# A change to a kernel

A Trainium2 kernel in Tile for eight cores. Each change is traced through the code before it is run; then its result is given, and at the end why.

## The inputs

From the reference program:

~~~python
kernel_name = 'mk_flamingo_gated_d1_seqx_r8_923132'
~~~

The reference program's inputs, by name, type and shape, before any split over the cores:

~~~text
x: bfloat16 [32, 64, 512]
ctx_4096: bfloat16 [32, 64, 512]
mask_1x1xSxS2_ff0: bfloat16 [1, 1, 64, 64]
g_xattn: bfloat16 [1]
g_ffn: bfloat16 [1]
L0_xattn_Wq: bfloat16 [4096, 512]
L0_xattn_Wk: bfloat16 [1024, 512]
L0_xattn_Wv: bfloat16 [1024, 512]
L0_xattn_Wo: bfloat16 [512, 4096]
L0_xattn_q_norm_w: bfloat16 [128]
L0_xattn_k_norm_w: bfloat16 [128]
L0_ffn_gate_w: bfloat16 [16, 512]
L0_ffn_w_gate_up: bfloat16 [16, 256, 512]
L0_ffn_w_down: bfloat16 [16, 512, 128]
L0_ffn_shared_w_gate_up: bfloat16 [1024, 512]
L0_ffn_shared_w_down: bfloat16 [512, 512]
~~~

## The kernel

This version passes the check below.

~~~python
from concourse import mybir
from concourse.masks import make_identity
import concourse.bass as bass
from concourse.libnrt import ArmIdentity
from concourse.kernels.custom_comms.operand import get_peer_info
BF = mybir.dt.bfloat16
F32 = mybir.dt.float32
FH = mybir.dt.float16
ALU = mybir.AluOpType
ACT = mybir.ActivationFunctionType
AX = mybir.AxisListType
PSUM = bass.MemoryType.PSUM
def input_shard_spec():
    C = ("core_a", "core_b", "hbm")
    return {
        "x": (C, None, None),
        "ctx_4096": (C, None, None),
        "L0_xattn_Wq": (C, None),
        "L0_xattn_Wv": (C, None),
        "L0_xattn_Wo": (None, C),
        "L0_ffn_w_gate_up": (C, None, None),
        "L0_ffn_w_down": (C, None, None),
        "L0_ffn_shared_w_gate_up": (C, None),
        "L0_ffn_shared_w_down": (C, None),
    }
def kernel(tc, ins, outs):
    nc = tc.nc
    out = outs[0]
    x, ctx = ins["x"], ins["ctx_4096"]
    Wq, Wk, Wv, Wo = (ins["L0_xattn_" + n] for n in ("Wq", "Wk", "Wv", "Wo"))
    GU, DN = ins["L0_ffn_w_gate_up"], ins["L0_ffn_w_down"]
    SGU, SD, GW = ins["L0_ffn_shared_w_gate_up"], ins["L0_ffn_shared_w_down"], ins["L0_ffn_gate_w"]
    mask = ins["mask_1x1xSxS2_ff0"]
    groups = [list(range(8))]
    NG = 8
    with (
        tc.sbuf_pool(name="per", bufs=1) as per,
        tc.sbuf_pool(name="wk", bufs=2) as wk,
        tc.tile_pool(name="psA", bufs=2, space=PSUM) as psA,
        tc.tile_pool(name="psB", bufs=1, space=PSUM) as psB,
    ):
        early_cm = tc.sbuf_pool(name="early", bufs=1)
        early = early_cm.__enter__()
        ctx_n = early.tile([128, 2, 512], BF, name="ctx_n")
        x_n = per.tile([128, 2, 512], BF, name="x_n")
        wq_n = early.tile([128, 4, 512], BF, name="wq_n")
        wk_n = early.tile([128, 8, 512], BF, name="wk_n")
        wv_n = early.tile([128, 512], BF, name="wv_n")
        wo_n = early.tile([128, 4, 512], BF, name="wo_n")
        gu_n = early.tile([128, 4, 512], BF, name="gu_n")
        dn_n = early.tile([128, 2, 4, 128], BF, name="dn_n")
        sgu_n = early.tile([128, 512], BF, name="sgu_n")
        sd_n = early.tile([64, 512], BF, name="sd_n")
        gw_n = early.tile([16, 512], BF, name="gw_n")
        maskt = per.tile([128, 64], BF, name="maskt")
        nw = per.tile([128, 2], BF, name="nw")
        gts = per.tile([128, 2], BF, name="gts")
        ctx_r = ctx[:, :, :].rearrange("(t b) s d -> (b s) t d", b=2)
        x_r = x[:, :, :].rearrange("(t b) s d -> (b s) t d", b=2)
        wk_r = Wk[:, :].rearrange("(a p) f -> p a f", p=128)
        nc.sync.dma_start(out=wq_n[:], in_=Wq[:, :].rearrange("(a p) f -> p a f", p=128))
        nc.scalar.dma_start(out=ctx_n[:], in_=ctx_r)
        nc.sync.dma_start(out=wk_n[:, 0:4, :], in_=wk_r[:, 0:4, :])
        nc.scalar.dma_start(out=x_n[:], in_=x_r)
        nc.sync.dma_start(out=wk_n[:, 4:8, :], in_=wk_r[:, 4:8, :])
        nc.sync.dma_start(out=wv_n[:], in_=Wv[:, :])
        with nc.allow_non_contiguous_dma(reason="tiny"):
            nc.sync.dma_start(out=nw[:, 0:1], in_=ins["L0_xattn_q_norm_w"][:].unsqueeze(1))
            nc.sync.dma_start(out=nw[:, 1:2], in_=ins["L0_xattn_k_norm_w"][:].unsqueeze(1))
        ET = mybir.EngineType
        order_cm = tc.manual_schedule(engines={ET.PE, ET.Activation, ET.DVE, ET.Pool})
        order_cm.__enter__()
        ident = per.tile([128, 128], BF, name="ident")
        make_identity(nc, ident[:])
        ones1 = per.tile([128, 1], BF, name="ones1")
        nc.vector.memset(ones1[:], 1.0)
        mhalf = per.tile([128, 8], F32, name="mhalf")
        nc.vector.memset(mhalf[:], -0.5)
        identh = per.tile([128, 128], FH, name="identh")
        nc.vector.tensor_copy(out=identh[:], in_=ident[:])
        iota = per.tile([128, 16], F32, name="iota")
        nc.gpsimd.iota(iota[:], [[1, 16]], base=0, channel_multiplier=0, allow_small_or_imprecise_dtypes=True)
        ptz = [per.tile([128, 2, 4, 128], FH, name=f"ptz{i}") for i in range(2)]
        rot = [0]
        inatt = []
        def big(shape, dt, name):
            if inatt:
                return psB.tile(shape, dt, name=name, tag="op", bufs=2)
            rot[0] = (rot[0] + 1) % 6
            if rot[0] < 2:
                return psA.tile(shape, dt, name=name, tag="big")
            if rot[0] < 4:
                return psB.tile(shape, dt, name=name, tag="op", bufs=2)
            return psB.tile(shape, dt, name=name, tag=("sp", "pt")[rot[0] - 4])
        def evac(out_ap, in_ap, eng):
            if eng == "v":
                return nc.vector.tensor_copy(out=out_ap, in_=in_ap)
            return nc.scalar.copy(out=out_ap, in_=in_ap)
        def tr4(dst, src, eng, dt=BF, rows=128):
            ps = big([128, 4, rows], dt, "ps_tr")
            for kb in range(4):
                nc.tensor.transpose(ps[:, kb, :], src[:, kb * 128:(kb + 1) * 128], (ident if dt == BF else identh)[0:rows, 0:rows])
            return evac(dst, ps[:], eng)
        def tr8(T, col, srcs, eng, dt=BF):
            ps = big([128, 2, 4, 128], dt, "ps_tr")
            for a in range(2):
                for kb in range(4):
                    nc.tensor.transpose(ps[:, a, kb, :], srcs[a][:, kb * 128:(kb + 1) * 128], (ident if dt == BF else identh)[:])
            return evac(T[:, :, col:col + 256].rearrange("p k (a f) -> p a k f", f=128), ps[:], eng)
        wq_t = [early.tile([128, 4, 256], BF, name=f"wq_t{h}") for h in range(2)]
        wo_t = [early.tile([128, 2, 512], BF, name=f"wo_t{h}") for h in range(2)]
        wv_t = early.tile([128, 4, 128], BF, name="wv_t")
        gu_t = per.tile([128, 4, 512], BF, name="gu_t")
        m_t = per.tile([128, 1792], BF, name="m_t")
        wq_all = [per.tile([128, 8, 4, 256], BF, name=f"wq_all{h}") for h in range(2)]
        wo_all = [per.tile([128, 8, 2, 512], BF, name=f"wo_all{h}") for h in range(2)]
        wkT = early.tile([128, 4, 1024], BF, name="wkT")
        wvT = early.tile([128, 8, 4, 128], BF, name="wvT")
        ctxT = early.tile([128, 4, 256], BF, name="ctxT")
        xT = per.tile([128, 4, 256], FH, name="xT")
        gT = per.tile([128, 4, 16], BF, name="gT")
        def gather(cc, dst, src, sem):
            return cc.remote_dma_broadcast_einops(dst, src, remote_sem=sem, repeat="R p f -> S p R f")
        def prep_wq(h):
            for a in range(2):
                g = tr4(wq_t[h][:, :, a * 128:(a + 1) * 128], wq_n[:, 2 * h + a, :], "vs"[a])
            return g
        def prep_wo(h):
            for j in range(2):
                ps = big([128, 4, 128], BF, "ps_wo")
                for a in range(4):
                    nc.tensor.transpose(ps[:, a, :], wo_n[:, a, (2 * h + j) * 128:(2 * h + j + 1) * 128], ident[:])
                evac(wo_t[h][:, j, :], ps[:].rearrange("p a f -> p (a f)"), "vs"[j])
        def after(load, dep):
            tc.add_manual_dep(load.ins, dep.ins.name, mybir.DependencyInfo(mybir.DependencyClass.Sync, mybir.DependencyReason.DATA), reason="dma queue order")
        cc_cm = tc.collective(replica_groups=groups, shared_outs=[wq_all[0][:], wq_all[1][:], wo_all[0][:], wo_all[1][:], wvT[:]], sems=5)
        cc = cc_cm.__enter__()
        def send(i, dst, src):
            inc = gather(cc, dst, src, cc.sems[i])
            cc.wait_inc(cc.sems[i], inc, acquire=[dst])
        def send_wq(h):
            send((0, 2)[h], wq_all[h][:].rearrange("p r k f -> p r (k f)"), wq_t[h][:].rearrange("p k f -> p (k f)"))
        def send_wo(h):
            send(3 + h, wo_all[h][:].rearrange("p r h f -> p r (h f)"), wo_t[h][:].rearrange("p h f -> p (h f)"))
        prep_wq(0)
        send_wq(0)
        gate0 = prep_wq(1)
        d = nc.sync.dma_start(out=wo_n[:], in_=Wo[:, :].rearrange("(a p) f -> p a f", p=128))
        after(d, gate0)
        mask2 = mask[:, :, :, :].rearrange("a b q k -> (a b q) k")
        for h in range(2):
            d = nc.sync.dma_start(out=maskt[h * 64:h * 64 + 64, :], in_=mask2)
            after(d, gate0)
        with nc.allow_non_contiguous_dma(reason="tiny"):
            for g, n in enumerate(("g_xattn", "g_ffn")):
                d = nc.sync.dma_start(out=gts[:, g:g + 1], in_=ins[n][:].unsqueeze(0).broadcast_to([128, 1]))
                after(d, gate0)
        for i in range(2):
            nc.gpsimd.memset(ptz[i][:], 0.0)
        def ln_stats(src):
            st = wk.tile([128, 6], F32, name="st")
            mv = wk.tile([128, 2], F32, name="mv")
            rs = wk.tile([128, 1], F32, name="rs")
            nc.vector.bn_stats(out=st[:], in_=src)
            nc.vector.bn_aggr(out=mv[:], in_=st[:])
            nc.vector.tensor_scalar(out=rs[:], in0=mv[:, 1:2], scalar1=1e-5, scalar2=None, op0=ALU.add)
            nc.gpsimd.tensor_tensor(out=rs[:], in0=rs[:], in1=mhalf[:, 0:1], op=ALU.pow)
            return mv, rs
        def ln_apply(src, dst, mvrs):
            mv, rs = mvrs
            nc.vector.tensor_scalar(out=dst, in0=src, scalar1=mv[:, 0:1], scalar2=rs[:], op0=ALU.subtract, op1=ALU.mult)
        def ln_lo(src, hi_part, mvrs, lo):
            mv, rs = mvrs
            f = wk.tile([128, 512], F32, name="lnf")
            nb = wk.tile([128, 1], F32, name="nb")
            nc.vector.tensor_scalar(out=nb[:], in0=mv[:, 0:1], scalar1=rs[:], scalar2=-1.0, op0=ALU.mult, op1=ALU.mult)
            nc.scalar.activation(out=f[:], in_=src, func=ACT.Identity, scale=rs[:], bias=nb[:])
            nc.gpsimd.tensor_tensor(out=lo, in0=f[:], in1=hi_part, op=ALU.subtract)
        xh = per.tile([128, 2, 512], FH, name="xh")
        wqk = per.tile([128, 1], F32, name="wqk")
        kT = per.tile([128, 8, 256], FH, name="kT")
        v_sb = per.tile([128, 2, 1024], FH, name="v_sb")
        kh = early.tile([128, 2, 1024], FH, name="kh")
        ksq = early.tile([128, 512], F32, name="ksq")
        kss = early.tile([128, 2, 8], F32, name="kss")
        kps = {}
        def k_mm(half, t):
            hs = slice(half * 512, half * 512 + 512)
            kp = psB.tile([128, 512], F32, name="kp", tag=f"acc{t}")
            for kb in range(4):
                nc.tensor.matmul(kp[:], ctxT[:, kb, t * 128:(t + 1) * 128], wkT[:, kb, hs], start=kb == 0, stop=kb == 3)
            kps[half, t] = kp
        def k_sq(half, t):
            kp = kps[half, t]
            for g in range(4):
                nc.scalar.activation(out=ksq[:, g * 128:(g + 1) * 128], in_=kp[:, g * 128:(g + 1) * 128], func=ACT.Square, accum_out=kss[:, t, half * 4 + g:half * 4 + g + 1])
            gs = slice(half * 4, half * 4 + 4)
            nc.vector.tensor_scalar(out=kss[:, t, gs], in0=kss[:, t, gs], scalar1=1.0 / 128, scalar2=1e-5, op0=ALU.mult, op1=ALU.add)
            nc.gpsimd.tensor_tensor(out=kss[:, t, gs], in0=kss[:, t, gs], in1=mhalf[:, 0:4], op=ALU.pow)
        def k_norm(half, t):
            hs = slice(half * 512, half * 512 + 512)
            gs = slice(half * 4, half * 4 + 4)
            return nc.vector.tensor_tensor(
                out=kh[:, t, hs].rearrange("p (g f) -> p g f", f=128),
                in0=kps[half, t][:].rearrange("p (g f) -> p g f", f=128),
                in1=kss[:, t, gs].unsqueeze(2).broadcast_to([128, 4, 128]), op=ALU.mult)
        def k_tr(half, t, name="ps_k"):
            gs = slice(half * 4, half * 4 + 4)
            ps = big([128, 4, 128], FH, name)
            for g in range(4):
                nc.tensor.transpose(ps[:, g, :], kh[:, t, (half * 4 + g) * 128:(half * 4 + g + 1) * 128], identh[:])
            nc.vector.tensor_scalar(out=kT[:, gs, t * 128:(t + 1) * 128], in0=ps[:], scalar1=wqk[:], scalar2=None, op0=ALU.mult)
        tr8(ctxT, 0, [ctx_n[:, 0, :], ctx_n[:, 1, :]], "v")
        tr8(wkT, 0, [wk_n[:, 0, :], wk_n[:, 1, :]], "s")
        tr8(wkT, 256, [wk_n[:, 2, :], wk_n[:, 3, :]], "v")
        mvrs = [ln_stats(x_n[:, t, :]) for t in range(2)]
        k_mm(0, 0)
        k_sq(0, 0)
        k_mm(0, 1)
        for t in range(2):
            ln_apply(x_n[:, t, :], xh[:, t, :], mvrs[t])
        tr8(wkT, 512, [wk_n[:, 4, :], wk_n[:, 5, :]], "v")
        k_sq(0, 1)
        gate1 = k_norm(0, 0)
        tr4(wv_t[:], wv_n[:], "s")
        send(1, wvT[:].rearrange("p r k f -> p r (k f)"), wv_t[:].rearrange("p k f -> p (k f)"))
        send_wq(1)
        tr8(xT, 0, [xh[:, 0, :], xh[:, 1, :]], "v", dt=FH)
        tr8(wkT, 768, [wk_n[:, 6, :], wk_n[:, 7, :]], "s")
        gate2 = k_norm(0, 1)
        for d in (
            nc.sync.dma_start(out=gu_n[:], in_=GU[:, :, :].rearrange("e (a p) f -> p (e a) f", p=128)),
            nc.sync.dma_start(out=dn_n[:], in_=DN[:, :, :].rearrange("e (a p) f -> p e a f", p=128)),
            nc.sync.dma_start(out=sgu_n[:], in_=SGU[:, :]),
            nc.sync.dma_start(out=sd_n[:], in_=SD[:, :]),
            nc.sync.dma_start(out=gw_n[:], in_=GW[:, :]),
        ):
            after(d, gate2)
        nc.vector.tensor_tensor(out=wqk[:], in0=nw[:, 0:1], in1=nw[:, 1:2], op=ALU.mult)
        def warm(n):
            junk = psB.tile([128, 512], F32, name="junk", tag="sp")
            for _ in range(n):
                nc.tensor.matmul(junk[:], ctxT[:, 0, 0:128], ctxT[:, 0:2, :].rearrange("p k f -> p (k f)"), start=True, stop=True)
        warm(1)
        k_tr(0, 0)
        warm(2)
        k_tr(0, 1)
        def prep_ffn(part):
            if part == 0:
                for a in range(2):
                    tr8(gu_t, a * 256, [gu_n[:, 2 * a, :], gu_n[:, 2 * a + 1, :]], "v")
                return
            tr4(m_t[:, 0:512].rearrange("p (k f) -> p k f", k=4), sgu_n[:], "v")
            tr4(m_t[:, 512:768].rearrange("p (k f) -> p k f", k=4), sd_n[:], "v", rows=64)
            ps = big([128, 8, 128], BF, "ps_dn")
            for e in range(2):
                for a in range(4):
                    nc.tensor.transpose(ps[:, e * 4 + a, :], dn_n[:, e, a, :], ident[:])
            evac(m_t[:, 768:1792].rearrange("p (a f) -> p a f", a=8), ps[:], "v")
            tr4(gT[:], gw_n[:], "v", rows=16)
        def v_proj(half):
            for t in range(2):
                hs = slice(half * 512, half * 512 + 512)
                vp = psB.tile([128, 512], F32, name="vp", tag="op", bufs=2)
                for kb in range(4):
                    nc.tensor.matmul(vp[:].rearrange("p (r f) -> p r f", r=4), ctxT[:, kb, t * 128:(t + 1) * 128], wvT[:, half * 4:half * 4 + 4, kb, :], start=kb == 0, stop=kb == 3)
                evac(v_sb[:, t, hs], vp[:], "vs"[t])
        oT = per.tile([128, 32, 256], FH, name="oT")
        acc = [psB.tile([128, 512], F32, name=f"at{t}", tag=f"acc{t}") for t in range(2)]
        st_ = [dict() for _ in range(NG)]
        def hi(i):
            return i // 4, 2 * (i % 4)
        def q_mm(i, hp):
            half, s0 = hi(i)
            qp = psA.tile([128, 2, 256], F32, name="qp", tag="big")
            for j in range(2):
                for kb in range(4):
                    nc.tensor.matmul(qp[:, j, :], wq_all[half][:, s0 + hp, kb, j * 128:(j + 1) * 128], xT[:, kb, :], start=kb == 0, stop=kb == 3)
            st_[i]["qp", hp] = qp
        def q_ev(i, hp):
            d = st_[i]
            if hp == 0:
                d["q"] = wk.tile([128, 4, 4, 64], FH, name="q_sb")
                d["q2"] = wk.tile([128, 4, 4, 64], BF, name="q2")
            qv = d["qp", hp][:].rearrange("p j (b s) -> p j b s", s=64)
            qo = d["q"][:, :, hp * 2:hp * 2 + 2, :].rearrange("p b j s -> p j b s")
            (nc.vector.tensor_copy if hp else nc.scalar.copy)(out=qo, in_=qv)
        def q_sq(i, hp):
            d = st_[i]
            nc.scalar.activation(out=d["q2"][:, :, hp * 2:hp * 2 + 2, :], in_=d["q"][:, :, hp * 2:hp * 2 + 2, :], func=ACT.Square)
        def s_mm(i):
            d = st_[i]
            _, s0 = hi(i)
            d["ssq"] = ssq = psB.tile([128, 8], F32, name="ssq", tag="pt")
            d["sp"] = sp = psB.tile([128, 8, 64], F32, name="sp", tag="sp")
            for hp in range(2):
                for b in range(4):
                    n = hp * 4 + b
                    nc.tensor.matmul(ssq[:, n:n + 1], d["q2"][:, b, hp * 2:hp * 2 + 2, :].rearrange("p j s -> p (j s)"), ones1[:], start=True, stop=True)
            for hp in range(2):
                for b in range(4):
                    n = hp * 4 + b
                    nc.tensor.matmul(sp[:, n, :], d["q"][:, b, hp * 2:hp * 2 + 2, :].rearrange("p j s -> p (j s)"), kT[:, s0 + hp, b * 64:(b + 1) * 64], start=True, stop=True)
        def bsl(t):
            return slice(0, 4) if t is None else slice(2 * t, 2 * t + 2)
        def hb(ap):
            return ap.rearrange("p (h b) -> p h b", b=4)
        def hbk(ap):
            return ap.rearrange("p (h b) k -> p h b k", b=4)
        def c_tiles(i):
            d = st_[i]
            if "rq" not in d:
                d["rq"] = wk.tile([128, 8], F32, name="rq")
                d["t1"] = wk.tile([128, 8, 64], F32, name="t1")
                d["nm"] = wk.tile([128, 8], F32, name="nm")
                d["ex"] = wk.tile([128, 8, 64], FH, name="ex")
                d["sm"] = wk.tile([128, 8], F32, name="sm")
                d["pr"] = wk.tile([128, 8, 64], FH, name="pr")
            return d
        def c_rq(i, t=None):
            d = c_tiles(i)
            rq, bs = hb(d["rq"][:])[:, :, bsl(t)], bsl(t)
            nc.vector.tensor_scalar(out=rq, in0=hb(d["ssq"][:])[:, :, bs], scalar1=128e-5, scalar2=None, op0=ALU.add)
            nc.gpsimd.tensor_tensor(out=rq, in0=rq, in1=hb(mhalf[:])[:, :, bs], op=ALU.pow)
        def bc(ap, t):
            return hb(ap)[:, :, bsl(t)].unsqueeze(3).broadcast_to([128, 2, 4 if t is None else 2, 64])
        def c_t1(i, t=None):
            d = c_tiles(i)
            t1 = hbk(d["t1"][:])[:, :, bsl(t)]
            nc.vector.tensor_tensor(out=t1, in0=hbk(d["sp"][:])[:, :, bsl(t)], in1=bc(d["rq"][:], t), op=ALU.mult)
            nc.gpsimd.tensor_tensor(out=t1, in0=t1, in1=maskt[:].unsqueeze(1).unsqueeze(1).broadcast_to([128, 2, 4 if t is None else 2, 64]), op=ALU.add)
        def c_max(i, t=None):
            d = c_tiles(i)
            nc.vector.tensor_reduce(out=hb(d["nm"][:])[:, :, bsl(t)], in_=hbk(d["t1"][:])[:, :, bsl(t)], axis=AX.X, op=ALU.max)
        def c_sub(i, t=None):
            d = c_tiles(i)
            t1 = hbk(d["t1"][:])[:, :, bsl(t)]
            nc.gpsimd.tensor_tensor(out=t1, in0=t1, in1=bc(d["nm"][:], t), op=ALU.subtract)
        def c_exp(i, t=None):
            d = c_tiles(i)
            nc.scalar.activation(out=hbk(d["ex"][:])[:, :, bsl(t)], in_=hbk(d["t1"][:])[:, :, bsl(t)], func=ACT.Exp)
        def c_pr(i, t=None):
            d = c_tiles(i)
            sm = hb(d["sm"][:])[:, :, bsl(t)]
            nc.vector.tensor_reduce(out=sm, in_=hbk(d["ex"][:])[:, :, bsl(t)], axis=AX.X, op=ALU.add)
            nc.vector.reciprocal(out=sm, in_=sm)
            nc.vector.tensor_tensor(out=hbk(d["pr"][:])[:, :, bsl(t)], in0=hbk(d["ex"][:])[:, :, bsl(t)], in1=bc(d["sm"][:], t), op=ALU.mult)
        def pt_mm(i, t=None):
            d = st_[i]
            tl = range(2) if t is None else [t]
            pt = psB.tile([128, 2, 2, 128], FH, name="pt", tag="pt")
            for tt in tl:
                for hp in range(2):
                    nc.tensor.transpose(pt[:, tt, hp, :], hbk(d["pr"][:])[:, hp, 2 * tt:2 * tt + 2, :].rearrange("p b k -> p (b k)"), identh[:])
            z = ptz[i % 2]
            ts = slice(0, 2) if t is None else slice(t, t + 1)
            for half in range(2):
                pp = slice(half * 64, half * 64 + 64)
                nc.scalar.copy(out=z[pp, ts, :, pp], in_=pt[pp, ts].rearrange("p t hp (j s) -> p t (hp j) s", s=64))
        def pv_mm(i, tl=(0, 1)):
            _, s0 = hi(i)
            z = ptz[i % 2]
            for t in tl:
                op_ = psB.tile([128, 4, 128], F32, name="op_", tag="op", bufs=2)
                for hp in range(2):
                    nc.tensor.matmul(op_[:, 2 * hp:2 * hp + 2, :], v_sb[:, t, (s0 + hp) * 128:(s0 + hp + 1) * 128], z[:, t, 2 * hp:2 * hp + 2, :], start=True, stop=True)
                st_[i]["op", t] = op_
        def o_ev(i, tl=(0, 1)):
            for t in tl:
                nc.scalar.copy(out=oT[:, i * 4:i * 4 + 4, t * 128:(t + 1) * 128], in_=st_[i]["op", t][:])
        def o_mm(t, i, j0=0, j1=4):
            half, s0 = hi(i)
            for j in range(j0, j1):
                hd = i * 4 + j
                nc.tensor.matmul(acc[t][:], oT[:, hd, t * 128:(t + 1) * 128], wo_all[half][:, s0 + j // 2, j % 2, :], start=hd == 0, stop=hd == 31)
        late_ = {}
        def open_ffn():
            cc_cm.__exit__(None, None, None)
            early_cm.__exit__(None, None, None)
            late_["cm"] = tc.tile_pool(name="late", bufs=1, reuse_waits="tile")
            late_["p"] = late_["cm"].__enter__()
            late_["gu"] = gu_all = late_["p"].tile([128, 8, 4, 512], BF, name="gu_all")
            late_["m"] = m_all = late_["p"].tile([128, 8, 1792], BF, name="m_all")
            with tc.collective(replica_groups=groups, shared_outs=[gu_all[:], m_all[:]], sems=2, stream="ffn") as c2:
                inc2 = gather(c2, gu_all[:].rearrange("p r k f -> p r (k f)"), gu_t[:].rearrange("p k f -> p (k f)"), c2.sems[0])
                inc3 = gather(c2, m_all[:], m_t[:], c2.sems[1])
                c2.wait_inc(c2.sems[0], inc2, acquire=[gu_all[:]])
                c2.wait_inc(c2.sems[1], inc3, acquire=[m_all[:]])
        inatt.append(1)
        tg = per.tile([128, 2], F32, name="tg")
        for i in range(NG):
            j1, j2, j3 = i - 1, i - 2, i - 3
            if j3 >= 0:
                c_pr(j3)
            q_mm(i, 0)
            q_ev(i, 0)
            q_sq(i, 0)
            if i == 0:
                k_mm(1, 0)
                k_sq(1, 0)
            if i == 1:
                prep_wo(1)
                send_wo(1)
            if j1 >= 0:
                s_mm(j1)
                c_rq(j1)
            if j2 >= 0:
                c_max(j2)
                c_sub(j2)
            if i >= 4:
                o_mm(0, i - 4, 0, 1)
            if j3 >= 0:
                pt_mm(j3)
            if j2 >= 0:
                c_exp(j2)
            q_mm(i, 1)
            q_ev(i, 1)
            if i == 0:
                k_norm(1, 0)
                k_mm(1, 1)
                k_sq(1, 1)
                q_sq(0, 1)
                prep_wo(0)
                send_wo(0)
                k_norm(1, 1)
            if i == 1:
                v_proj(0)
                k_tr(1, 0)
                k_tr(1, 1)
            if i == 2:
                prep_ffn(0)
            if j1 >= 0:
                c_t1(j1)
            if i >= 4:
                o_mm(0, i - 4, 1, 4)
            if j3 >= 0:
                pv_mm(j3)
            if i > 0:
                q_sq(i, 1)
            if j3 >= 0:
                o_ev(j3)
            if i == 3:
                prep_ffn(1)
            if i == 4:
                v_proj(1)
                nc.scalar.activation(out=tg[:], in_=gts[:], func=ACT.Tanh)
                open_ffn()
        s_mm(7)
        c_rq(7, 0)
        c_rq(7, 1)
        c_pr(5)
        c_max(6)
        c_sub(6)
        o_mm(1, 0)
        pt_mm(5)
        c_exp(6)
        c_t1(7, 0)
        c_t1(7, 1)
        o_mm(1, 1)
        pv_mm(5)
        o_ev(5)
        c_max(7, 0)
        c_sub(7, 0)
        c_pr(6)
        o_mm(0, 4)
        c_exp(7, 0)
        c_max(7, 1)
        c_sub(7, 1)
        pt_mm(6)
        o_mm(1, 2)
        c_pr(7, 0)
        pv_mm(6)
        o_ev(6)
        c_exp(7, 1)
        o_mm(0, 5)
        pt_mm(7, 0)
        c_pr(7, 1)
        o_mm(1, 3)
        pv_mm(7, (0,))
        o_ev(7, (0,))
        o_mm(0, 6)
        pt_mm(7, 1)
        o_mm(0, 7)
        pv_mm(7, (1,))
        o_ev(7, (1,))
        for i in range(4, 8):
            o_mm(1, i)
        late, late_cm, gu_all, m_all = late_["p"], late_["cm"], late_["gu"], late_["m"]
        at = acc
        inatt.clear()
        x1 = late.tile([128, 2, 512], F32, name="x1")
        x2h = xh
        x2T = xT
        x2l = late.tile([128, 2, 512], FH, name="x2l")
        x2lT = late.tile([128, 4, 256], FH, name="x2lT")
        cT = late.tile([16, 256], FH, name="cT")
        silu_warm = wk.tile([128, 1], F32, name="silu_warm")
        nc.scalar.activation(out=silu_warm[:], in_=mhalf[:, 0:1], func=ACT.Silu)
        def ln2_a(t):
            nc.vector.scalar_tensor_tensor(out=x1[:, t, :], in0=at[t][:], scalar=tg[:, 0:1], in1=x_n[:, t, :], op0=ALU.mult, op1=ALU.add)
            return ln_stats(x1[:, t, :])
        def x2_tr(t, src, dst):
            for h in range(2):
                ps = big([128, 2, 128], FH, "ps_x2")
                for k in range(2):
                    kb = 2 * h + k
                    nc.tensor.transpose(ps[:, k, :], src[:, t, kb * 128:(kb + 1) * 128], identh[:])
                evac(dst[:, 2 * h:2 * h + 2, t * 128:(t + 1) * 128], ps[:], "vs"[h])
        def router_a(t):
            lp = psB.tile([128, 16], F32, name="lp", tag=f"acc{t}")
            for part in range(2):
                for kb in range(4):
                    nc.tensor.matmul(lp[:], (x2T, x2lT)[part][:, kb, t * 128:(t + 1) * 128], gT[:, kb, :], start=part + kb == 0, stop=part + kb == 4)
            lg = wk.tile([128, 16], F32, name="lg")
            nc.vector.tensor_copy(out=lg[:], in_=lp[:])
            mx = wk.tile([128, 8], F32, name="mx")
            ix = wk.tile([128, 8], mybir.dt.uint32, name="ix")
            ixf = wk.tile([128, 2], F32, name="ixf")
            nc.vector.max(out=mx[:], in_=lg[:])
            dd = wk.tile([128, 1], F32, name="dd")
            nc.vector.tensor_tensor(out=dd[:], in0=mx[:, 0:1], in1=mx[:, 1:2], op=ALU.subtract)
            nc.scalar.activation(out=dd[:], in_=dd[:], func=ACT.Tanh, scale=0.5)
            nc.vector.max_index(out=ix[:], in_max=mx[:], in_values=lg[:])
            nc.vector.tensor_copy(out=ixf[:], in_=ix[:, 0:2])
            w12 = wk.tile([128, 2], F32, name="w12")
            nc.gpsimd.tensor_scalar(out=w12[:, 0:1], in0=dd[:], scalar1=0.5, scalar2=0.5, op0=ALU.mult, op1=ALU.add)
            nc.gpsimd.tensor_scalar(out=w12[:, 1:2], in0=dd[:], scalar1=-0.5, scalar2=0.5, op0=ALU.mult, op1=ALU.add)
            c1 = wk.tile([128, 16], F32, name="c1")
            c2 = wk.tile([128, 16], F32, name="c2")
            cb = wk.tile([128, 16], FH, name="cb")
            nc.gpsimd.tensor_scalar(out=c1[:], in0=iota[:], scalar1=ixf[:, 0:1], scalar2=w12[:, 0:1], op0=ALU.is_equal, op1=ALU.mult)
            nc.gpsimd.tensor_scalar(out=c2[:], in0=iota[:], scalar1=ixf[:, 1:2], scalar2=w12[:, 1:2], op0=ALU.is_equal, op1=ALU.mult)
            nc.gpsimd.tensor_tensor(out=cb[:], in0=c1[:], in1=c2[:], op=ALU.add)
            return cb
        c_dram = [nc.dram_tensor(f"c_dram{t}", [16, 128], FH) for t in range(2)]
        c_all = wo_all[0][:].rearrange("p r h f -> p (r h f)")[:, 0:4096].bitcast(FH).rearrange("p (e t) -> p e t", e=16)
        def router_b(t, cb):
            ts = slice(t * 128, (t + 1) * 128)
            cp = big([16, 128], FH, "cp")
            nc.tensor.transpose(cp[:], cb[:], identh[:])
            nc.vector.tensor_copy(out=cT[:, ts], in_=cp[:])
            nc.sync.dma_start(out=c_dram[t][:, :], in_=cT[:, ts])
            nc.sync.dma_start(out=c_all[:, :, ts], in_=c_dram[t][:, :].unsqueeze(0).broadcast_to([128, 16, 128]))
        wq_flat = [w[:].rearrange("p r k f -> p (r k f)") for w in wq_all]
        acts = wq_flat[1][:, 0:5120].rearrange("p (i t) -> p i t", t=256)
        tms, cbps = {}, {}
        def up(i, t=None):
            ts = slice(0, 256) if t is None else slice(t * 128, t * 128 + 128)
            n = ts.stop - ts.start
            gp = big([128, 2, n], F32, "gp")
            for j in range(2):
                for kb in range(4):
                    if i < 4:
                        w = m_all[:, j * 4 + i, kb * 128:(kb + 1) * 128]
                    else:
                        r, el = (i - 4) // 2, (i - 4) % 2
                        o = el * 256 + j * 128
                        w = gu_all[:, r, kb, o:o + 128]
                    nc.tensor.matmul(gp[:, j, :], w, x2T[:, kb, ts], start=kb == 0, stop=kb == 3)
            sg = wk.tile([128, 256], BF, name="sg", bufs=3)
            nc.scalar.activation(out=sg[:, ts], in_=gp[:, 0, :], func=ACT.Silu)
            nc.vector.tensor_tensor(out=acts[:, i, ts], in0=gp[:, 1, :], in1=sg[:, ts], op=ALU.mult)
        def combine(i):
            nc.vector.tensor_tensor(out=acts[:, i, :], in0=acts[:, i, :], in1=c_all[:, i - 4, :], op=ALU.mult)
        mr0 = ln2_a(0)
        ln_apply(x1[:, 0, :], x2h[:, 0, :], mr0)
        ln_lo(x1[:, 0, :], x2h[:, 0, :], mr0, x2l[:, 0, :])
        x2_tr(0, x2h, x2T)
        mr1 = ln2_a(1)
        up(0, 0)
        ln_apply(x1[:, 1, :], x2h[:, 1, :], mr1)
        ln_lo(x1[:, 1, :], x2h[:, 1, :], mr1, x2l[:, 1, :])
        for i in range(1, 4):
            up(i, 0)
        x2_tr(1, x2h, x2T)
        x2_tr(0, x2l, x2lT)
        cb0 = router_a(0)
        up(4, 0)
        up(5, 0)
        for i in range(4):
            up(i, 1)
        x2_tr(1, x2l, x2lT)
        cb1 = router_a(1)
        router_b(0, cb0)
        up(4, 1)
        up(5, 1)
        up(6)
        router_b(1, cb1)
        for i in range(7, 20):
            up(i)
            if i >= 13:
                combine(2 * i - 22)
                combine(2 * i - 21)
        combine(18)
        combine(19)
        order_cm.__exit__(None, None, None)
        y_bf = wq_flat[1][:, 5120:6144].rearrange("p (t f) -> p t f", t=2)
        y_all = [wq_flat[0][:, 0:4096].rearrange("p (r f) -> p r f", r=8)] + [wq_flat[0][:, 4096 + h * 2048:6144 + h * 2048].rearrange("p (r f) -> p r f", r=8) for h in range(2)]
        out_r = out[:, :, :].rearrange("(r t b) s d -> t (b s) r d", t=2, b=2)
        def down(ps, t, c0, cn):
            for i in range(20):
                if i < 4:
                    r0, rn = c0 // 64, cn // 64
                    w = m_all[:, r0:r0 + rn, 512 + i * 64:512 + (i + 1) * 64]
                    o = ps.rearrange("p (r f) -> p r f", r=rn)
                else:
                    r, el = (i - 4) // 2, (i - 4) % 2
                    w = m_all[:, r, 768 + el * 512 + c0:768 + el * 512 + c0 + cn]
                    o = ps
                nc.tensor.matmul(o, acts[:, i, t * 128:(t + 1) * 128], w, start=i == 0, stop=i == 19)
        at_logical = {a.logical: a.pa for a in (ArmIdentity(k, n=128) for k in range(128))}
        def ship(cc, n, t, c0, cn):
            src = y_bf[:, t, c0:c0 + cn]
            for arm in tc.SwitchCoreId([ET.Pool], n=128):
                rank = arm.logical % 8
                base = arm.logical - rank
                root = at_logical[base]
                if rank:
                    peer = get_peer_info(arm.pa, root)
                    cc.remote_dma(y_all[n][:, rank, :], src, remote_sem=cc.sems[n], pid=root.pnc, routing_id=root.rid, dma_engine_mask=peer.peer_dma_mask)
                else:
                    if n == 0:
                        cc.wait_entry_barrier(synchronizes=[y_all[n]])
                    total = sum(get_peer_info(at_logical[base + r], root).peer_dma_mask.bit_count() for r in range(1, 8))
                    cc.wait_inc(cc.sems[n], total, acquire=[y_all[n]])
            nc.scalar.dma_start(out=out_r[t][:, 0, c0:c0 + cn], in_=src)
            nc.sync.dma_start(out=out_r[t][:, 1:8, c0:c0 + cn], in_=y_all[n][:, 1:8, :])
        with tc.collective(replica_groups=groups, shared_outs=y_all, sems=3, stream="out") as cc:
            yp = [psB.tile([128, 512], F32, name="yp0", tag="acc0")]
            down(yp[0][:], 0, 0, 512)
            nc.vector.scalar_tensor_tensor(out=y_bf[:, 0, :], in0=yp[0][:], scalar=tg[:, 1:2], in1=x1[:, 0, :], op0=ALU.mult, op1=ALU.add)
            ship(cc, 0, 0, 0, 512)
            for h in range(2):
                yh = psB.tile([128, 256], F32, name="yh", tag=("acc1", "acc0")[h])
                down(yh[:], 1, h * 256, 256)
                nc.vector.scalar_tensor_tensor(out=y_bf[:, 1, h * 256:h * 256 + 256], in0=yh[:], scalar=tg[:, 1:2], in1=x1[:, 1, h * 256:h * 256 + 256], op0=ALU.mult, op1=ALU.add)
                ship(cc, 1 + h, 1, h * 256, 256)
        late_cm.__exit__(None, None, None)
~~~

## The check

Each version is built for the chip and then run in the instruction-level simulator with its race detector on. The run must end, and the outputs must be finite and agree with the reference within bounds. A version can fail by a data race, a semaphore race, a deadlock, NaN or inf, wrong values, a read of memory that it has not written, or a refusal by the build. The simulator fills memory that was never written with NaN and refuses most reads of bytes that still belong to an earlier tile. Tile gives a tile its slot at its first write; tiles of one tag take their slots in the order in which the code first writes them, while other ready work may be reordered; a deadlock over slots is found when the kernel is built.

## Change 1, to the kernel above

~~~diff
--- before.py
+++ after.py
@@ -85,6 +85,9 @@
         inatt = []
         def big(shape, dt, name):
             if inatt:
+                rot[0] = (rot[0] + 1) % 4 if inatt[0] else 2 + (rot[0] + 1) % 2
+                if rot[0] < 2:
+                    return psB.tile(shape, dt, name=name, tag=f"acc{rot[0]}")
                 return psB.tile(shape, dt, name=name, tag="op", bufs=2)
             rot[0] = (rot[0] + 1) % 6
             if rot[0] < 2:
@@ -224,7 +227,6 @@
         gate1 = k_norm(0, 0)
         tr4(wv_t[:], wv_n[:], "s")
         send(1, wvT[:].rearrange("p r k f -> p r (k f)"), wv_t[:].rearrange("p k f -> p (k f)"))
-        send_wq(1)
         tr8(xT, 0, [xh[:, 0, :], xh[:, 1, :]], "v", dt=FH)
         tr8(wkT, 768, [wk_n[:, 6, :], wk_n[:, 7, :]], "s")
         gate2 = k_norm(0, 1)
@@ -248,10 +250,10 @@
         def prep_ffn(part):
             if part == 0:
                 for a in range(2):
-                    tr8(gu_t, a * 256, [gu_n[:, 2 * a, :], gu_n[:, 2 * a + 1, :]], "v")
+                    tr8(gu_t, a * 256, [gu_n[:, 2 * a, :], gu_n[:, 2 * a + 1, :]], "vs"[a])
                 return
             tr4(m_t[:, 0:512].rearrange("p (k f) -> p k f", k=4), sgu_n[:], "v")
-            tr4(m_t[:, 512:768].rearrange("p (k f) -> p k f", k=4), sd_n[:], "v", rows=64)
+            tr4(m_t[:, 512:768].rearrange("p (k f) -> p k f", k=4), sd_n[:], "s", rows=64)
             ps = big([128, 8, 128], BF, "ps_dn")
             for e in range(2):
                 for a in range(4):
@@ -261,12 +263,12 @@
         def v_proj(half):
             for t in range(2):
                 hs = slice(half * 512, half * 512 + 512)
-                vp = psB.tile([128, 512], F32, name="vp", tag="op", bufs=2)
+                vp = big([128, 512], F32, "vp")
                 for kb in range(4):
                     nc.tensor.matmul(vp[:].rearrange("p (r f) -> p r f", r=4), ctxT[:, kb, t * 128:(t + 1) * 128], wvT[:, half * 4:half * 4 + 4, kb, :], start=kb == 0, stop=kb == 3)
                 evac(v_sb[:, t, hs], vp[:], "vs"[t])
         oT = per.tile([128, 32, 256], FH, name="oT")
-        acc = [psB.tile([128, 512], F32, name=f"at{t}", tag=f"acc{t}") for t in range(2)]
+        acc = {}
         st_ = [dict() for _ in range(NG)]
         def hi(i):
             return i // 4, 2 * (i % 4)
@@ -370,6 +372,8 @@
                 nc.scalar.copy(out=oT[:, i * 4:i * 4 + 4, t * 128:(t + 1) * 128], in_=st_[i]["op", t][:])
         def o_mm(t, i, j0=0, j1=4):
             half, s0 = hi(i)
+            if t not in acc:
+                acc[t] = psB.tile([128, 512], F32, name=f"at{t}", tag=f"acc{t}")
             for j in range(j0, j1):
                 hd = i * 4 + j
                 nc.tensor.matmul(acc[t][:], oT[:, hd, t * 128:(t + 1) * 128], wo_all[half][:, s0 + j // 2, j % 2, :], start=hd == 0, stop=hd == 31)
@@ -386,7 +390,8 @@
                 inc3 = gather(c2, m_all[:], m_t[:], c2.sems[1])
                 c2.wait_inc(c2.sems[0], inc2, acquire=[gu_all[:]])
                 c2.wait_inc(c2.sems[1], inc3, acquire=[m_all[:]])
-        inatt.append(1)
+        inatt.append(0)
+        rot[0] = 0
         tg = per.tile([128, 2], F32, name="tg")
         for i in range(NG):
             j1, j2, j3 = i - 1, i - 2, i - 3
@@ -396,8 +401,10 @@
             q_ev(i, 0)
             q_sq(i, 0)
             if i == 0:
+                send_wq(1)
                 k_mm(1, 0)
                 k_sq(1, 0)
+            inatt[0] = i
             if i == 1:
                 prep_wo(1)
                 send_wo(1)
@@ -429,6 +436,9 @@
                 k_tr(1, 1)
             if i == 2:
                 prep_ffn(0)
+                prep_ffn(1)
+            if i == 3:
+                v_proj(1)
             if j1 >= 0:
                 c_t1(j1)
             if i >= 4:
@@ -440,9 +450,6 @@
             if j3 >= 0:
                 o_ev(j3)
             if i == 3:
-                prep_ffn(1)
-            if i == 4:
-                v_proj(1)
                 nc.scalar.activation(out=tg[:], in_=gts[:], func=ACT.Tanh)
                 open_ffn()
         s_mm(7)
@@ -564,35 +571,37 @@
             nc.vector.tensor_tensor(out=acts[:, i, :], in0=acts[:, i, :], in1=c_all[:, i - 4, :], op=ALU.mult)
         mr0 = ln2_a(0)
         ln_apply(x1[:, 0, :], x2h[:, 0, :], mr0)
-        ln_lo(x1[:, 0, :], x2h[:, 0, :], mr0, x2l[:, 0, :])
         x2_tr(0, x2h, x2T)
         mr1 = ln2_a(1)
+        ln_lo(x1[:, 0, :], x2h[:, 0, :], mr0, x2l[:, 0, :])
         up(0, 0)
+        up(1, 0)
         ln_apply(x1[:, 1, :], x2h[:, 1, :], mr1)
-        ln_lo(x1[:, 1, :], x2h[:, 1, :], mr1, x2l[:, 1, :])
-        for i in range(1, 4):
+        for i in range(2, 6):
             up(i, 0)
         x2_tr(1, x2h, x2T)
+        up(6, 0)
+        up(7, 0)
+        ln_lo(x1[:, 1, :], x2h[:, 1, :], mr1, x2l[:, 1, :])
         x2_tr(0, x2l, x2lT)
         cb0 = router_a(0)
-        up(4, 0)
-        up(5, 0)
-        for i in range(4):
+        for i in range(5):
             up(i, 1)
         x2_tr(1, x2l, x2lT)
+        up(5, 1)
         cb1 = router_a(1)
         router_b(0, cb0)
-        up(4, 1)
-        up(5, 1)
-        up(6)
+        up(6, 1)
+        up(7, 1)
+        up(8)
+        up(9)
         router_b(1, cb1)
-        for i in range(7, 20):
+        for i in range(10, 20):
             up(i)
-            if i >= 13:
-                combine(2 * i - 22)
-                combine(2 * i - 21)
-        combine(18)
-        combine(19)
+            if i >= 14:
+                for k in range(3):
+                    if 3 * i - 38 + k < 20:
+                        combine(3 * i - 38 + k)
         order_cm.__exit__(None, None, None)
         y_bf = wq_flat[1][:, 5120:6144].rearrange("p (t f) -> p t f", t=2)
         y_all = [wq_flat[0][:, 0:4096].rearrange("p (r f) -> p r f", r=8)] + [wq_flat[0][:, 4096 + h * 2048:6144 + h * 2048].rearrange("p (r f) -> p r f", r=8) for h in range(2)]
~~~

### Trace

1. Hunks in order.
- `big`: in attention it rotates `rot` and may return tags `acc0`/`acc1` as well as `op`.
- `send_wq(1)` (sem 2, `wq_all[1]`) leaves the prologue and reappears at i=0.
- `prep_ffn`: the second `gu_t` evacuation and the `sd_n` one go to ScalarE.
- `v_proj` takes its PSUM tile from `big`.
- `acc` becomes a dict, filled in `o_mm`.
- `inatt.append(0)`, `rot[0] = 0`, and `inatt[0] = i` in the loop.
- `prep_ffn(1)` moves to i=2, `v_proj(1)` to i=3, tanh and `open_ffn` to the end of i=3.
- The tail reorders `ln_lo`, `up`, `router_*` and `combine`.

2. Does `if inatt:` still hold while the element is 0? The list is `[0]`, which is non-empty and so truthy. `inatt.clear()` later empties it. During i=0, `2 + (rot[0] + 1) % 2` gives only 2 or 3, so only `op` is returned. From i=1 the value cycles modulo 4, with 0 meaning `acc0` and 1 meaning `acc1`.

3. Running `rot` by hand.
- i=0, `prep_wo(0)`: 3, 2, both `op`.
- i=1, `prep_wo(1)`: 3 (`op`), 0 (`acc0`). `v_proj(0)`: 1 (`acc1`), 2 (`op`). `k_tr(1,0)`: 3 (`op`). `k_tr(1,1)`: 0 (`acc0`).
- i=2, `prep_ffn(0)`: 1 (`acc1`), 2 (`op`). `prep_ffn(1)`: 3 (`op`), 0 (`acc0`), 1 (`acc1`), 2 (`op`).
- i=3, `v_proj(1)`: 3 (`op`), 0 (`acc0`).
- i≥4: no call of `big` before the clear.

4. Can a rotated tile take `acc0` while `kp` still lives there? `k_mm(1,0)` and `k_mm(1,1)` write `acc0` and `acc1` in i=0. Their last readers are `k_norm(1,0)` and `k_norm(1,1)`, both traced inside i=0. The first rotated use is in i=1, so the slot release comes from earlier DVE work.

5. Could the accumulator `at0` be allocated before those temporaries and hold the slot? `if t not in acc:` runs first at i=4, `o_mm(0, 0, 0, 1)`, after the last `acc0` use in i=3 (`v_proj(1)`, t=1, evacuated by ScalarE). `at1` comes with `o_mm(1, 0)` after the loop; the last `acc1` temporary is `ps_dn` in i=2. No temporary takes either tag until `router_a`, whose `lp` follows `ln2_a(0)` and `ln2_a(1)`, the readers of `at`. `at[t][:]` works on a dict with keys 0 and 1.

6. Does any in-order engine wait on something later in the code? PE, ACT, DVE and Pool follow code order. Each slot wait in step 3 is for an evacuation written earlier: for example `v_proj(0)` t=0 waits for `k_norm(1,1)`, and `ps_dn` waits for the `gu_t` evacuation. All edges point back in one common order, so no slot cycle forms. The `op_` tiles of `pv_mm(0)` in i=3 follow `v_proj(1)`, and the latter's `evac` calls stand before them.

7. Sizes. `vp` is 512 fp32, 2 KiB. `tr8` is 2·4·128 bf16, 2 KiB. `ps_dn` is 8·128 bf16, 2 KiB. Each fits one bank. The pools still use 2 + 2 + 1 + 1 + 1 + 1 = 8 banks. The Trainium skill's PSUM page says that `first_mm` clears bits over the whole bank; the `at` groups own their banks from i=4 on, so no other group's start clears them between hd=0 and hd=31.

8. New ScalarE evacuations: PSUM bf16 read, SBUF bf16 write through `nc.scalar.copy`. The PSUM page permits ScalarE reads of any dtype at element alignment. For `sd_n`, `ps` is [128,4,64] and the destination `m_t[:, 512:768]` is 4·64 columns; the shapes agree. The `gu_t` halves are columns 0:256 and 256:512, which are disjoint.

9. `send_wq(1)`: source `wq_t[1]` is written by `prep_wq(1)` in the prologue. The destination's first reader is `q_mm(4,0)`, since `half` is i//4. The wait on `cc.sems[2]` with `acquire=[dst]` is traced in i=0, four trips earlier. Could two sends share a semaphore? Indices 0, 1, 2, 3, 4 are used once each. All cores run the same order 0, 1, 2, 3, 4, and the send needs nothing that another core would only supply after receiving it.

10. `open_ffn` at i=3 closes `early`. Which readers of early tiles remain? `wo_n`/`wo_t` end with `send_wo(1)` in i=1; `kh` with `k_tr(1,1)` in i=1; `gu_n`, `sgu_n`, `sd_n`, `dn_n`, `gw_n` in i=2; `ctxT` and `wvT` with `v_proj(1)` in i=3, before the call. `q_mm` for i≥4 uses `xT` and `wq_all`, both in `per`. No later access to an early tile exists.

11. Sources of the second collective: `gu_t` and `m_t` 0:1792 are complete after `prep_ffn(0)` and `prep_ffn(1)` in i=2, with columns 0:512, 512:768 and 768:1792 all written. How the collective's exit treats outstanding source reads from `wq_t[1]` or `wo_t` is in undisplayed code; the change keeps those sends before the exit and keeps all their `wait_inc` calls.

12. Does reading `wq_all[1]` and `wo_all[0]` only after the exit lose a wait? Each was named in a `wait_inc` acquire before the exit. `wo_all[1]` was already first read after the exit in the earlier version, and these tiles are in `per`, which stays open. No bytes are reassigned until `acts` and `c_all`, after the last `q_mm` and `o_mm`.

13. `v_proj(1)` in i=3: `v_sb[:, :, 512:1024]` is first read by `pv_mm(4)` in i=7, so the move only brings the write forward. The tanh in i=3 needs `gts`, loaded in the prologue.

14. The `ln_lo` moves: `ln_lo(..., mr0, ...)` now runs after `ln2_a(1)` has taken new `mv` and `rs`. `wk` has bufs=2, so `mr0` and `mr1` occupy both slots; no third `ln_stats` follows. `x2l[:,0]` is written before `x2_tr(0, x2l, x2lT)`, and `x2l[:,1]` before `x2_tr(1, x2l, x2lT)`. `router_a(0)` and `router_a(1)` each follow their own two transposes.

15. `up` coverage. t=0: 0, 1, 2–5, 6, 7. t=1: 0–4, 5, 6, 7. Whole width: 8, 9, 10–19. Each half is written once. `up(0,1)` follows `x2_tr(1, x2h, x2T)`. The `sg` tile has three slots, each consumed by the next multiply.

16. `combine`, with base 3i−38: i=14 gives 4, 5, 6; i=15 gives 7, 8, 9; i=16 gives 10–12; i=17 gives 13–15; i=18 gives 16–18; i=19 gives 19, with 20 and 21 filtered out. Each of 4–19 occurs once, and the tightest case, 18, follows `up(18)`. `c_all` is filled by both `router_b` calls before i=10, so every read has a writer. The two live `cb` tiles fit bufs=2.

17. Weighing. No fault survived. The riskiest new access is the reuse of `acc0`/`acc1` as scratch during attention; it is closed by the late first writes of `at0` and `at1` in `o_mm` and by the absence of `big` calls from i=4 until the clear. The earlier close of `early` is next, closed by `v_proj(1)` standing before `open_ffn`. The version should pass, with residual doubt in collective internals not printed.

Verdict before the run: it passes the check (chance of passing: 88 in 100).

### Result

The version passed the check.

## Why change 1 passed

A near version deadlocked:

~~~text
concourse.bass_interp.DeadlockException: Deadlock detected!
Tile ps_wo_389 (needed by I-390, InstMatmult from kernel.py::133) is waiting for a slot of tag 'acc1' of pool 'psB' (bufs=1); all of that tag's slots are held by kp_377.
If the tiles on a line above must be live at the same time, raise bufs= for their tag or give some of them another tag.
Core 0, ins I-391, InstMatmult from kernel.py::133 deadlocked waiting for instruction I-390, InstMatmult from kernel.py::133 to start in instruction I-391
Core 0, ins I-392, InstMatmult from kernel.py::133 deadlocked waiting for instruction I-391, InstMatmult from kernel.py::133 to start in instruction I-392
[cut]
~~~

From that version to this one:

~~~diff
--- before.py
+++ after.py
@@ -86,6 +86,8 @@
         def big(shape, dt, name):
             if inatt:
-                rot[0] ^= 1
-                return psB.tile(shape, dt, name=name, tag=f"acc{rot[0] & 1}")
+                rot[0] = (rot[0] + 1) % 4 if inatt[0] else 2 + (rot[0] + 1) % 2
+                if rot[0] < 2:
+                    return psB.tile(shape, dt, name=name, tag=f"acc{rot[0]}")
+                return psB.tile(shape, dt, name=name, tag="op", bufs=2)
             rot[0] = (rot[0] + 1) % 6
             if rot[0] < 2:
@@ -389,5 +391,5 @@
                 c2.wait_inc(c2.sems[0], inc2, acquire=[gu_all[:]])
                 c2.wait_inc(c2.sems[1], inc3, acquire=[m_all[:]])
-        inatt.append(1)
+        inatt.append(0)
         rot[0] = 0
         tg = per.tile([128, 2], F32, name="tg")
@@ -403,4 +405,5 @@
                 k_mm(1, 0)
                 k_sq(1, 0)
+            inatt[0] = i
             if i == 1:
                 prep_wo(1)
~~~

The fragile place is trip i=0. There `k_mm(1, 1)` writes `kp` under tag `acc1`, which has one slot. Its last reader, `k_norm(1, 1)`, is written only after `prep_wo(0)` and `send_wo(0)`.

The near version took every tile that `big` returns during attention from `tag=f"acc{rot[0] & 1}"`. With `rot[0] = 0`, the first `ps_wo` flips it to 1 and asks for `acc1`. The message names that wait: `ps_wo_389` needs a slot of `acc1` "held by kp_377". The evacuation of the j=0 `ps_wo` is on VectorE, ahead of `k_norm(1, 1)` in the code. The manual schedule includes `ET.DVE`, so `k_norm(1, 1)` very likely stood behind that evacuation. The evacuation waits for the transposes, and they wait for the slot: a cycle.

In this version `inatt.append(0)` makes trip 0 take `2 + (rot[0] + 1) % 2`, so both `ps_wo` tiles get `op`. `inatt[0] = i` first becomes non-zero at i=1, after `k_norm(1, 1)` has been written. The passing kernel before the change was protected by returning only `tag="op"` during attention.

The deciding rule is from the message and the code: a single-slot tag cannot be asked for again ahead of its holder's last reader when that reader stands behind the new tile's own work on an engine that keeps code order.

On a chip. No chip run of this version is shown, and a pass in the simulator leaves that open.

The trace in hindsight. The forecast was right. Steps 2 and 4 decided it: trip 0 yields only `op`, and `acc0`/`acc1` are reused only after both `k_norm` calls.

Step 7 is false in one clause: "the `at` groups own their banks from i=4 on". Only `at0` does; `at1` is first written by `o_mm(1, 0)` after the loop. Its conclusion stands, since no other tile takes `acc1` after that write until `router_a(1)`.

Step 13 is false: "first read by pv_mm(4) in i=7". `pv_mm` takes `s0` as `2 * (i % 4)`, so `pv_mm(2)` has `s0` = 4 and reads columns from 512, in trip i=5. `v_proj(1)` in i=3 still precedes it.

Step 16 is false: "the tightest case, 18". `combine(19)` directly follows `up(19)` and is tighter.

Step 11 left the collective's exit to unseen code. The pass settles that doubt for the simulator.

To carry over. When temporaries are moved onto a one-slot tag inside a hand-ordered loop, find the current holder's last reader in code order, and check that the first new tile of that tag is written after it on every trip, the first included.
